# A change to a kernel

A Trainium2 kernel in Tile for eight cores. Each change is traced through the code before it is run; then its result is given, and at the end why.

## The inputs

From the reference program:

~~~python
kernel_name = 'mk_flamingo_gated_d1_seqx_r4_3d1d4a'
~~~

The reference program's inputs, by name, type and shape, before any split over the cores:

~~~text
x: bfloat16 [8, 512, 256]
ctx_1024: bfloat16 [8, 512, 256]
g_xattn: bfloat16 [1]
g_ffn: bfloat16 [1]
L0_xattn_w_q: bfloat16 [256, 256]
L0_xattn_b_q: bfloat16 [256]
L0_xattn_w_k: bfloat16 [256, 256]
L0_xattn_b_k: bfloat16 [256]
L0_xattn_w_v: bfloat16 [256, 256]
L0_xattn_b_v: bfloat16 [256]
L0_xattn_w_o: bfloat16 [256, 256]
L0_xattn_b_o: bfloat16 [256]
L0_ffn_gate_w: bfloat16 [8, 256]
L0_ffn_expert_w: bfloat16 [8, 256, 256]
~~~

## The kernel

This version passes the check below.

~~~python
import numpy as np
import ml_dtypes
import concourse.bass as bass
import concourse.tile as tile
from concourse import mybir
from concourse.libnrt import (
    PhysicalAddress,
    get_dma_mask_from_physical,
    logical_to_physical_core_id,
)
BF = mybir.dt.bfloat16
F32 = mybir.dt.float32
ALU = mybir.AluOpType
ACT = mybir.ActivationFunctionType
AX = mybir.AxisListType
ET = mybir.EngineType
BIG = -1.0e30
def input_shard_spec():
    return {
        "x": (("core_a", "core_b", "hbm"), None, None),
        "ctx_1024": (("core_a", "core_b", "hbm"), None, None),
    }
def _constants():
    ident = np.eye(128, dtype=np.float32)
    maskl = np.zeros((128, 2, 2, 64), np.float32)
    maskr = np.zeros((128, 2, 64), np.float32)
    for r in range(128):
        for half in range(2):
            k = 32 * half + r % 32
            maskl[r, half, :, k] = 1.0
            maskr[r, half, :k] = BIG
    par = np.zeros((128, 2), np.float32)
    for r in range(128):
        par[r, (r // 16) % 2] = 1.0
    sel = np.zeros((128, 8, 128), np.float32)
    for e in range(8):
        sel[e, e, :] = 1.0
    parts = [ident, maskl.reshape(128, 256), maskr.reshape(128, 128), np.full((128, 64), 1 / 128.0, np.float32), sel.reshape(128, 1024), par]
    return np.concatenate(parts, axis=1).astype(ml_dtypes.bfloat16)
def kernel(tc, ins, outs):
    nc = tc.nc
    out = outs[0]
    groups = [list(range(8))]
    table = nc.inline_tensor(_constants(), name="consts_tab")
    with (
        tc.sbuf_pool(name="const", bufs=1) as cp,
        tc.sbuf_pool(name="work", bufs=2) as wp,
        tc.sbuf_pool(name="pp", bufs=6) as pp,
        tc.psum_pool(name="ps", bufs=4) as ps_s,
        tc.psum_pool(name="po", bufs=1) as ps_o,
        tc.psum_pool(name="pm", bufs=1) as ps_m,
    ):
        nct = 128 + 256 + 128 + 64 + 1024 + 2
        consts = cp.tile([128, nct], BF, name="consts")
        x_sb = cp.tile([128, 4, 256], BF, name="x_sb")
        c_sb = cp.tile([128, 4, 256], BF, name="c_sb")
        nc.sync.dma_start(out=x_sb[:], in_=ins["x"][0].rearrange("(j p) d -> p j d", p=128))
        nc.scalar.dma_start(out=c_sb[:], in_=ins["ctx_1024"][0].rearrange("(j p) d -> p j d", p=128))
        nc.sync.dma_start(out=consts[:], in_=table[:])
        w_sb = {}
        for i, n in enumerate(("w_q", "w_k", "w_v", "w_o")):
            t = cp.tile([128, 2, 256], BF, name="sb_" + n)
            eng = (nc.scalar, nc.sync)[i % 2]
            eng.dma_start(out=t[:], in_=ins["L0_xattn_" + n][:].rearrange("(c p) n -> p c n", p=128))
            w_sb[n] = t
        bqk = cp.tile([128, 2, 2], BF, name="bqk")
        nc.gpsimd.dma_start(out=bqk[:, 0, :], in_=ins["L0_xattn_b_q"][:].rearrange("(c p) -> p c", p=128))
        nc.gpsimd.dma_start(out=bqk[:, 1, :], in_=ins["L0_xattn_b_k"][:].rearrange("(c p) -> p c", p=128))
        bvo = cp.tile([128, 2, 256], BF, name="bvo")
        nc.gpsimd.dma_start(out=bvo[:, 0, :], in_=ins["L0_xattn_b_v"][:].partition_broadcast(128))
        nc.gpsimd.dma_start(out=bvo[:, 1, :], in_=ins["L0_xattn_b_o"][:].partition_broadcast(128))
        gg = cp.tile([128, 2], BF, name="gg")
        nc.gpsimd.dma_start(out=gg[:, 0:1], in_=ins["g_xattn"][:].partition_broadcast(128))
        nc.gpsimd.dma_start(out=gg[:, 1:2], in_=ins["g_ffn"][:].partition_broadcast(128))
        gw = cp.tile([8, 256], BF, name="gw")
        nc.gpsimd.dma_start(out=gw[:], in_=ins["L0_ffn_gate_w"][:])
        we = cp.tile([128, 8, 2, 256], BF, name="we")
        for e in range(0, 8, 2):
            nc.sync.dma_start(out=we[:, e : e + 2], in_=ins["L0_ffn_expert_w"][e : e + 2].rearrange("e (c p) h -> p e c h", p=128))
        o = 0
        ident = consts[:, o : o + 128]; o += 128
        maskl = consts[:, o : o + 256].rearrange("p (a k) -> p a k", a=2); o += 256
        maskr = consts[:, o : o + 128].rearrange("p (a k) -> p a k", a=2); o += 128
        c128 = consts[:, o : o + 64]; o += 64
        sel = consts[:, o : o + 1024].rearrange("p (e m) -> p e m", e=8); o += 1024
        par = consts[:, o : o + 2]
        nc.scalar.preload_act_table_set("natural_log_exp_and_others")
        bqkf = cp.tile([128, 2, 2], F32, name="bqkf")
        nc.vector.tensor_copy(out=bqkf[:], in_=bqk[:])
        parf = cp.tile([128, 2], F32, name="parf")
        nc.vector.tensor_copy(out=parf[:], in_=par)
        epsc = cp.tile([128, 1], F32, name="epsc")
        nc.vector.memset(epsc[:], 1e-5)
        tg = cp.tile([128, 2], F32, name="tg")
        nc.scalar.activation(out=tg[:], in_=gg[:], func=ACT.Exp, scale=2.0)
        nc.vector.tensor_scalar(out=tg[:], in0=tg[:], scalar1=1.0, scalar2=None, op0=ALU.add)
        nc.vector.reciprocal(out=tg[:], in_=tg[:])
        nc.vector.tensor_scalar(out=tg[:], in0=tg[:], scalar1=-2.0, scalar2=1.0, op0=ALU.mult, op1=ALU.add)
        wvp = cp.tile([128, 2, 2, 8, 2, 16], BF, name="wvp")
        bvp = cp.tile([128, 2, 8, 2, 16], BF, name="bvp")
        nc.gpsimd.memset(wvp[:], 0.0)
        nc.gpsimd.memset(bvp[:], 0.0)
        for pr in range(2):
            nc.gpsimd.tensor_copy(
                out=wvp[:, :, pr, :, pr, :],
                in_=w_sb["w_v"][:].rearrange("p c (a b d) -> p c a b d", a=8, b=2)[:, :, :, pr, :],
            )
            nc.gpsimd.tensor_copy(
                out=bvp[:, pr, :, pr, :],
                in_=bvo[:, 0, :].rearrange("p (a b d) -> p a b d", a=8, b=2)[:, :, pr, :],
            )
        xb = cp.tile([128, 4, 256], F32, name="xb")
        tbo = cp.tile([128, 256], F32, name="tbo")
        nc.gpsimd.tensor_scalar(out=tbo[:], in0=bvo[:, 1, :], scalar1=tg[:, 0:1], scalar2=None, op0=ALU.mult)
        for j in range(4):
            nc.gpsimd.tensor_tensor(out=xb[:, j, :], in0=x_sb[:, j, :], in1=tbo[:], op=ALU.add)
        def layer_norm_stats(src, n, tag):
            mv = wp.tile([128, n, 2], F32, name="mv" + tag)
            for j in range(n):
                st = wp.tile([128, 6], F32, name="st" + tag)
                nc.vector.bn_stats(out=st[:], in_=src[j])
                nc.vector.bn_aggr(out=mv[:, j, :], in_=st[:])
            rs = wp.tile([128, n], F32, name="rs" + tag)
            nc.scalar.activation(out=rs[:], in_=mv[:, :, 1], func=ACT.Ln, bias=epsc[:])
            nc.scalar.activation(out=rs[:], in_=rs[:], func=ACT.Exp, scale=-0.5)
            return mv, rs
        def transpose8(src, dst):
            pt = ps_m.tile([128, 2, 512], BF, name="pt")
            for j in range(4):
                for kc in range(2):
                    nc.tensor.transpose(pt[:, kc, 128 * j : 128 * j + 128], src[:, j, 128 * kc : 128 * kc + 128], ident)
            nc.scalar.copy(out=dst[:], in_=pt[:])
        cT = cp.tile([128, 2, 512], BF, name="cT")
        transpose8(c_sb, cT)
        mv, rs = layer_norm_stats([x_sb[:, j, :] for j in range(4)], 4, "a")
        xn = cp.tile([128, 4, 256], BF, name="xn")
        for j in range(4):
            nc.vector.tensor_scalar(out=xn[:, j, :], in0=x_sb[:, j, :], scalar1=mv[:, j, 0:1], scalar2=rs[:, j : j + 1], op0=ALU.subtract, op1=ALU.mult)
        xT = cp.tile([128, 2, 512], BF, name="xT")
        transpose8(xn, xT)
        QT, KT2 = [], []
        for hc in range(2):
            pk = ps_s.tile([128, 512], F32, name="s")
            for kc in range(2):
                nc.tensor.matmul(pk[:], lhsT=w_sb["w_k"][:, kc, 128 * hc : 128 * hc + 128], rhs=cT[:, kc, :], start=kc == 0, stop=kc == 1)
            kt = cp.tile([128, 512], BF, name=f"kt{hc}")
            nc.scalar.activation(out=kt[:], in_=pk[:], func=ACT.Identity, bias=bqkf[:, 1, hc : hc + 1])
            k2 = cp.tile([128, 8, 2, 64], BF, name=f"k2{hc}")
            for pr in range(2):
                nc.vector.tensor_scalar(out=k2[:, :, pr, :], in0=kt[:].rearrange("p (c k) -> p c k", c=8), scalar1=parf[:, pr : pr + 1], scalar2=None, op0=ALU.mult)
            KT2.append(k2)
        for hc in range(2):
            pq = ps_s.tile([128, 512], F32, name="s")
            for kc in range(2):
                nc.tensor.matmul(pq[:], lhsT=w_sb["w_q"][:, kc, 128 * hc : 128 * hc + 128], rhs=xT[:, kc, :], start=kc == 0, stop=kc == 1)
            q = cp.tile([128, 512], BF, name=f"q{hc}")
            nc.vector.tensor_scalar(out=q[:], in0=pq[:], scalar1=bqkf[:, 0, hc : hc + 1], scalar2=None, op0=ALU.add)
            QT.append(q)
        gwT = cp.tile([128, 2, 8], BF, name="gwT")
        pg = ps_m.tile([128, 2, 8], BF, name="pt")
        for kc in range(2):
            nc.tensor.transpose(pg[:, kc, :], gw[:, 128 * kc : 128 * kc + 128], ident[0:8, 0:8])
        nc.vector.tensor_copy(out=gwT[:], in_=pg[:])
        weT = cp.tile([128, 8, 2, 256], BF, name="weT")
        def expert_transpose(e):
            pt = ps_m.tile([128, 2, 256], BF, name="pt")
            for hc in range(2):
                for fc in range(2):
                    nc.tensor.transpose(pt[:, hc, 128 * fc : 128 * fc + 128], we[:, e, fc, 128 * hc : 128 * hc + 128], ident)
            nc.vector.tensor_copy(out=weT[:, e], in_=pt[:])
        res = cp.tile([128, 4, 256], BF, name="res")
        recv = cp.tile([128, 8, 4, 256], BF, name="recv")
        coll = tc.collective(replica_groups=groups, shared_outs=[recv[:]], sems=4)
        cc = coll.__enter__()
        O = [ps_o.tile([128, 512], F32, name=f"o{hc}") for hc in range(2)]
        def attend(c):
            n = 512 - 64 * c
            pv = ps_m.tile([128, 256], F32, name="pv")
            for pr in range(2):
                dst = pv[64 * pr : 64 * pr + 64, :]
                for kc in range(2):
                    nc.tensor.matmul(dst, lhsT=cT[:, kc, 64 * c : 64 * c + 64], rhs=wvp[:, kc, pr], start=kc == 0, stop=False)
                nc.tensor.matmul(dst, lhsT=c128, rhs=bvp[:, pr], start=False, stop=True)
            z = wp.tile([128, 8], F32, name="z")
            P = []
            for hc in range(2):
                for p in range(4):
                    r = slice(32 * p, 32 * p + 32)
                    s = ps_s.tile([128, 512], F32, name="s")
                    nc.tensor.matmul(s[:, 0:n], lhsT=KT2[hc][r, c], rhs=QT[hc][r, 64 * c :], start=True, stop=False)
                    for half in range(2):
                        nc.tensor.matmul(s[:, 0:64], lhsT=maskl[r, half, :], rhs=maskr[r, half, :], start=False, stop=half == 1)
                    pe = pp.tile([128, 512], BF, name="pe", bufs=18)
                    nc.scalar.activation(out=pe[:, 0:n], in_=s[:, 0:n], func=ACT.Exp, scale=0.25, accum_out=z[:, 4 * hc + p : 4 * hc + p + 1])
                    P.append(pe)
            rz = wp.tile([128, 8], F32, name="rz")
            nc.vector.reciprocal(out=rz[:], in_=z[:])
            vp = wp.tile([128, 8, 32], BF, name="vp")
            nc.vector.tensor_tensor(out=vp[:], in0=pv[:].rearrange("p (a d) -> p a d", a=8), in1=rz[:].unsqueeze(2).broadcast_to([128, 8, 32]), op=ALU.mult)
            for hc in range(2):
                for p in range(4):
                    r = slice(32 * p, 32 * p + 32)
                    nc.tensor.matmul(O[hc][r, 64 * c :], lhsT=vp[:, 4 * hc + p, :], rhs=P[4 * hc + p][:, 0:n], start=c == 0, stop=c == 7, skip_group_check=True, tile_position=(0, 32 * p))
        def finish(j):
            tsl = slice(128 * j, 128 * j + 128)
            ot = wp.tile([128, 2, 128], BF, name="ot")
            for hc in range(2):
                nc.vector.tensor_copy(out=ot[:, hc, :], in_=O[hc][:, tsl])
            pa = ps_m.tile([128, 256], F32, name="pv")
            for hc in range(2):
                nc.tensor.matmul(pa[:], lhsT=ot[:, hc, :], rhs=w_sb["w_o"][:, hc, :], start=hc == 0, stop=hc == 1)
            x1 = wp.tile([128, 256], F32, name="x1")
            nc.vector.scalar_tensor_tensor(out=x1[:], in0=pa[:], scalar=tg[:, 0:1], in1=xb[:, j, :], op0=ALU.mult, op1=ALU.add)
            mv, rs = layer_norm_stats([x1[:]], 1, "b")
            y = wp.tile([128, 256], BF, name="y")
            nc.vector.tensor_scalar(out=y[:], in0=x1[:], scalar1=mv[:, 0, 0:1], scalar2=rs[:, 0:1], op0=ALU.subtract, op1=ALU.mult)
            py = ps_m.tile([128, 2, 128], BF, name="pt")
            for kc in range(2):
                nc.tensor.transpose(py[:, kc, :], y[:, 128 * kc : 128 * kc + 128], ident)
            yT = wp.tile([128, 2, 128], BF, name="yT")
            nc.vector.tensor_copy(out=yT[:], in_=py[:])
            psc = ps_m.tile([128, 8], F32, name="pt")
            for kc in range(2):
                nc.tensor.matmul(psc[:], lhsT=yT[:, kc, :], rhs=gwT[:, kc, :], start=kc == 0, stop=kc == 1)
            sc = wp.tile([128, 8], F32, name="sc")
            nc.vector.tensor_copy(out=sc[:], in_=psc[:])
            mx = wp.tile([128, 1], F32, name="mx")
            nc.vector.tensor_reduce(out=mx[:], in_=sc[:], axis=AX.X, op=ALU.max)
            oh = wp.tile([128, 8], BF, name="oh")
            nc.vector.tensor_scalar(out=oh[:], in0=sc[:], scalar1=mx[:, 0:1], scalar2=None, op0=ALU.is_ge)
            pot = ps_m.tile([8, 128], BF, name="pt")
            nc.tensor.transpose(pot[:], oh[:], ident)
            ohT = wp.tile([8, 128], BF, name="ohT")
            nc.vector.tensor_copy(out=ohT[:], in_=pot[:])
            ym = wp.tile([128, 8, 2, 128], BF, name="ym")
            for half in range(2):
                pb = ps_m.tile([128, 4, 128], F32, name="pt")
                for e in range(4):
                    nc.tensor.matmul(pb[:, e, :], lhsT=sel[0:8, 4 * half + e, :], rhs=ohT[:], start=True, stop=True)
                ob = wp.tile([128, 4, 128], BF, name="ob")
                nc.scalar.copy(out=ob[:], in_=pb[:])
                for kc in range(2):
                    nc.vector.tensor_tensor(
                        out=ym[:, 4 * half : 4 * half + 4, kc, :],
                        in0=ob[:],
                        in1=yT[:, kc, :].unsqueeze(1).broadcast_to([128, 4, 128]),
                        op=ALU.mult,
                    )
            pf = ps_m.tile([128, 256], F32, name="pv")
            for e in range(8):
                for kc in range(2):
                    nc.tensor.matmul(pf[:], lhsT=ym[:, e, kc, :], rhs=weT[:, e, kc, :], start=e == 0 and kc == 0, stop=False, skip_group_check=True)
            for kc in range(2):
                nc.tensor.matmul(pf[:, 128 * kc : 128 * kc + 128], lhsT=yT[:, kc, :], rhs=ident, start=False, stop=True, skip_group_check=True)
            nc.vector.scalar_tensor_tensor(out=res[:, j, :], in0=pf[:], scalar=tg[:, 1:2], in1=x1[:], op0=ALU.mult, op1=ALU.add)
        def send(j):
            for arm in tc.SwitchCoreId([ET.Pool], n=128):
                rank = arm.logical % 8
                root = logical_to_physical_core_id(arm.logical - rank, arm.node_id_4, trn_type="TRN2")
                if rank:
                    pa = PhysicalAddress.from_phys(root, node_id=arm.node_id_4)
                    cc.remote_dma(
                        recv[:, rank, j, :],
                        res[:, j, :],
                        remote_sem=cc.sems[j],
                        pid=pa.pnc,
                        routing_id=pa.rid,
                        dma_engine_mask=get_dma_mask_from_physical(int(arm) % 128, root),
                    )
                else:
                    cc.wait_entry_barrier(synchronizes=[recv[:]])
                    inc = 0
                    for r in range(1, 8):
                        src = logical_to_physical_core_id(arm.logical + r, arm.node_id_4, trn_type="TRN2")
                        inc += bin(get_dma_mask_from_physical(src, int(arm) % 128)).count("1")
                    cc.wait_inc(cc.sems[j], inc, acquire=[recv[:]])
                    dst = out[:].rearrange("b (j p) d -> j p b d", p=128)[j]
                    nc.gpsimd.dma_start(out=dst[:, 1:8, :], in_=recv[:, 1:8, j, :])
                    nc.gpsimd.dma_start(out=dst[:, 0, :], in_=res[:, j, :])
        for c in range(8):
            attend(c)
            if c == 1:
                for e in range(8):
                    expert_transpose(e)
            if c % 2 == 1:
                finish(c // 2)
                send(c // 2)
        coll.__exit__(None, None, None)
~~~

## The check

Each version is built for the chip and then run in the instruction-level simulator with its race detector on. The run must end, and the outputs must be finite and agree with the reference within bounds. A version can fail by a data race, a semaphore race, a deadlock, NaN or inf, wrong values, a read of memory that it has not written, or a refusal by the build. The simulator fills memory that was never written with NaN and refuses most reads of bytes that still belong to an earlier tile. Tile gives a tile its slot at its first write; tiles of one tag take their slots in the order in which the code first writes them, while other ready work may be reordered; a deadlock over slots is found when the kernel is built.

## Change 1, to the kernel above

~~~diff
--- before.py
+++ after.py
@@ -21,7 +21,6 @@
         "ctx_1024": (("core_a", "core_b", "hbm"), None, None),
     }
 def _constants():
-    ident = np.eye(128, dtype=np.float32)
     maskl = np.zeros((128, 2, 2, 64), np.float32)
     maskr = np.zeros((128, 2, 64), np.float32)
     for r in range(128):
@@ -30,229 +29,311 @@
             maskl[r, half, :, k] = 1.0
             maskr[r, half, :k] = BIG
     par = np.zeros((128, 2), np.float32)
+    pm = np.zeros((128, 2), np.float32)
     for r in range(128):
         par[r, (r // 16) % 2] = 1.0
-    sel = np.zeros((128, 8, 128), np.float32)
-    for e in range(8):
-        sel[e, e, :] = 1.0
-    parts = [ident, maskl.reshape(128, 256), maskr.reshape(128, 128), np.full((128, 64), 1 / 128.0, np.float32), sel.reshape(128, 1024), par]
+        pm[r, r // 64] = 1.0
+    rev = np.broadcast_to(8.0 - np.arange(8, dtype=np.float32), (128, 8))
+    parts = [maskl.reshape(128, 256), maskr.reshape(128, 128), np.full((128, 128), 1 / 128.0, np.float32), rev, pm, par]
     return np.concatenate(parts, axis=1).astype(ml_dtypes.bfloat16)
 def kernel(tc, ins, outs):
     nc = tc.nc
     out = outs[0]
     groups = [list(range(8))]
-    table = nc.inline_tensor(_constants(), name="consts_tab")
+    consts_np = _constants()
+    nct = consts_np.shape[1]
+    table = nc.inline_tensor(consts_np, name="consts_tab")
+    pe, act, dve, pool, sp = nc.tensor, nc.scalar, nc.vector, nc.gpsimd, nc.sync
     with (
         tc.sbuf_pool(name="const", bufs=1) as cp,
         tc.sbuf_pool(name="work", bufs=2) as wp,
-        tc.sbuf_pool(name="pp", bufs=6) as pp,
+        tc.sbuf_pool(name="pp", bufs=18) as pp,
         tc.psum_pool(name="ps", bufs=4) as ps_s,
         tc.psum_pool(name="po", bufs=1) as ps_o,
         tc.psum_pool(name="pm", bufs=1) as ps_m,
+        tc.manual_schedule(engines={ET.PE, ET.Activation, ET.DVE, ET.Pool, ET.SP}),
     ):
-        nct = 128 + 256 + 128 + 64 + 1024 + 2
+        ident = cp.tile([128, 128], BF, name="ident")
+        pool.memset(ident[:], 1.0)
+        pool.affine_select(out=ident[:], in_=ident[:], pattern=[[-1, 128]], compare_op=ALU.is_equal, fill=0.0, base=0, channel_multiplier=1)
+        epsc = cp.tile([128, 1], F32, name="epsc")
+        dve.memset(epsc[:], 1e-5)
         consts = cp.tile([128, nct], BF, name="consts")
         x_sb = cp.tile([128, 4, 256], BF, name="x_sb")
         c_sb = cp.tile([128, 4, 256], BF, name="c_sb")
-        nc.sync.dma_start(out=x_sb[:], in_=ins["x"][0].rearrange("(j p) d -> p j d", p=128))
-        nc.scalar.dma_start(out=c_sb[:], in_=ins["ctx_1024"][0].rearrange("(j p) d -> p j d", p=128))
-        nc.sync.dma_start(out=consts[:], in_=table[:])
+        sp.dma_start(out=x_sb[:], in_=ins["x"][0].rearrange("(j p) d -> p j d", p=128))
+        act.dma_start(out=c_sb[:], in_=ins["ctx_1024"][0].rearrange("(j p) d -> p j d", p=128))
         w_sb = {}
-        for i, n in enumerate(("w_q", "w_k", "w_v", "w_o")):
+        for n, eng in (("w_q", sp), ("w_k", act), ("w_v", sp)):
             t = cp.tile([128, 2, 256], BF, name="sb_" + n)
-            eng = (nc.scalar, nc.sync)[i % 2]
             eng.dma_start(out=t[:], in_=ins["L0_xattn_" + n][:].rearrange("(c p) n -> p c n", p=128))
             w_sb[n] = t
+        act.preload_act_table_set("natural_log_exp_and_others")
+        sp.dma_start(out=consts[:], in_=table[:])
+        wo = cp.tile([128, 2, 256], BF, name="sb_w_o")
+        sp.dma_start(out=wo[:], in_=ins["L0_xattn_w_o"][:].rearrange("(c p) n -> p c n", p=128))
         bqk = cp.tile([128, 2, 2], BF, name="bqk")
-        nc.gpsimd.dma_start(out=bqk[:, 0, :], in_=ins["L0_xattn_b_q"][:].rearrange("(c p) -> p c", p=128))
-        nc.gpsimd.dma_start(out=bqk[:, 1, :], in_=ins["L0_xattn_b_k"][:].rearrange("(c p) -> p c", p=128))
+        pool.dma_start(out=bqk[:, 1, :], in_=ins["L0_xattn_b_k"][:].rearrange("(c p) -> p c", p=128))
+        pool.dma_start(out=bqk[:, 0, :], in_=ins["L0_xattn_b_q"][:].rearrange("(c p) -> p c", p=128))
         bvo = cp.tile([128, 2, 256], BF, name="bvo")
-        nc.gpsimd.dma_start(out=bvo[:, 0, :], in_=ins["L0_xattn_b_v"][:].partition_broadcast(128))
-        nc.gpsimd.dma_start(out=bvo[:, 1, :], in_=ins["L0_xattn_b_o"][:].partition_broadcast(128))
+        pool.dma_start(out=bvo[:, 0, :], in_=ins["L0_xattn_b_v"][:].partition_broadcast(128))
+        pool.dma_start(out=bvo[:, 1, :], in_=ins["L0_xattn_b_o"][:].partition_broadcast(128))
         gg = cp.tile([128, 2], BF, name="gg")
-        nc.gpsimd.dma_start(out=gg[:, 0:1], in_=ins["g_xattn"][:].partition_broadcast(128))
-        nc.gpsimd.dma_start(out=gg[:, 1:2], in_=ins["g_ffn"][:].partition_broadcast(128))
+        pool.dma_start(out=gg[:, 0:1], in_=ins["g_xattn"][:].partition_broadcast(128))
+        pool.dma_start(out=gg[:, 1:2], in_=ins["g_ffn"][:].partition_broadcast(128))
         gw = cp.tile([8, 256], BF, name="gw")
-        nc.gpsimd.dma_start(out=gw[:], in_=ins["L0_ffn_gate_w"][:])
+        pool.dma_start(out=gw[:], in_=ins["L0_ffn_gate_w"][:])
         we = cp.tile([128, 8, 2, 256], BF, name="we")
         for e in range(0, 8, 2):
-            nc.sync.dma_start(out=we[:, e : e + 2], in_=ins["L0_ffn_expert_w"][e : e + 2].rearrange("e (c p) h -> p e c h", p=128))
+            sp.dma_start(out=we[:, e : e + 2], in_=ins["L0_ffn_expert_w"][e : e + 2].rearrange("e (c p) h -> p e c h", p=128))
         o = 0
-        ident = consts[:, o : o + 128]; o += 128
         maskl = consts[:, o : o + 256].rearrange("p (a k) -> p a k", a=2); o += 256
         maskr = consts[:, o : o + 128].rearrange("p (a k) -> p a k", a=2); o += 128
-        c128 = consts[:, o : o + 64]; o += 64
-        sel = consts[:, o : o + 1024].rearrange("p (e m) -> p e m", e=8); o += 1024
-        par = consts[:, o : o + 2]
-        nc.scalar.preload_act_table_set("natural_log_exp_and_others")
+        c128 = consts[:, o : o + 128]; o += 128
+        rev = consts[:, o : o + 8]; o += 8
+        pmask = consts[:, o : o + 2]; o += 2
+        par = consts[:, o : o + 2]; o += 2
+        warm = ps_m.tile([128, 512], F32, name="m2")
+        for i in range(24):
+            pe.matmul(warm[:, 0:128], lhsT=ident[:], rhs=ident[:], start=True, stop=True)
+        mv = cp.tile([128, 4, 2], F32, name="mva")
+        rs = cp.tile([128, 4], F32, name="rsa")
+        for j in range(4):
+            st = wp.tile([128, 6], F32, name="st")
+            dve.bn_stats(out=st[:], in_=x_sb[:, j, :])
+            dve.bn_aggr(out=mv[:, j, :], in_=st[:])
+        cT = cp.tile([128, 2, 512], BF, name="cT")
+        xT = cp.tile([128, 2, 512], BF, name="xT")
+        def transpose8(src, tag):
+            pt = ps_s.tile([128, 2, 512], BF, name="s")
+            for kc in range(2):
+                for j in range(4):
+                    pe.transpose(pt[:, kc, 128 * j : 128 * j + 128], src[:, j, 128 * kc : 128 * kc + 128], ident[:])
+            return pt
+        pt = transpose8(c_sb, "c")
+        act.copy(out=cT[:, 0, :], in_=pt[:, 0, :])
+        act.activation(out=rs[:], in_=mv[:, :, 1], func=ACT.Ln, bias=epsc[:])
+        act.activation(out=rs[:], in_=rs[:], func=ACT.Exp, scale=-0.5)
+        dve.tensor_copy(out=cT[:, 1, :], in_=pt[:, 1, :])
+        cT2 = cp.tile([128, 2, 8, 2, 64], BF, name="cT2")
+        for kc in range(2):
+            pool.tensor_copy(out=cT2[:, kc], in_=cT[:, kc, :].rearrange("p (c k) -> p c k", c=8).unsqueeze(2).broadcast_to([128, 8, 2, 64]))
+        nmr = cp.tile([128, 1], F32, name="nmr")
+        xn = cp.tile([128, 4, 256], BF, name="xn")
         bqkf = cp.tile([128, 2, 2], F32, name="bqkf")
-        nc.vector.tensor_copy(out=bqkf[:], in_=bqk[:])
+        dve.tensor_copy(out=bqkf[:], in_=bqk[:])
         parf = cp.tile([128, 2], F32, name="parf")
-        nc.vector.tensor_copy(out=parf[:], in_=par)
-        epsc = cp.tile([128, 1], F32, name="epsc")
-        nc.vector.memset(epsc[:], 1e-5)
-        tg = cp.tile([128, 2], F32, name="tg")
-        nc.scalar.activation(out=tg[:], in_=gg[:], func=ACT.Exp, scale=2.0)
-        nc.vector.tensor_scalar(out=tg[:], in0=tg[:], scalar1=1.0, scalar2=None, op0=ALU.add)
-        nc.vector.reciprocal(out=tg[:], in_=tg[:])
-        nc.vector.tensor_scalar(out=tg[:], in0=tg[:], scalar1=-2.0, scalar2=1.0, op0=ALU.mult, op1=ALU.add)
-        wvp = cp.tile([128, 2, 2, 8, 2, 16], BF, name="wvp")
-        bvp = cp.tile([128, 2, 8, 2, 16], BF, name="bvp")
-        nc.gpsimd.memset(wvp[:], 0.0)
-        nc.gpsimd.memset(bvp[:], 0.0)
-        for pr in range(2):
-            nc.gpsimd.tensor_copy(
-                out=wvp[:, :, pr, :, pr, :],
-                in_=w_sb["w_v"][:].rearrange("p c (a b d) -> p c a b d", a=8, b=2)[:, :, :, pr, :],
-            )
-            nc.gpsimd.tensor_copy(
-                out=bvp[:, pr, :, pr, :],
-                in_=bvo[:, 0, :].rearrange("p (a b d) -> p a b d", a=8, b=2)[:, :, pr, :],
-            )
-        xb = cp.tile([128, 4, 256], F32, name="xb")
-        tbo = cp.tile([128, 256], F32, name="tbo")
-        nc.gpsimd.tensor_scalar(out=tbo[:], in0=bvo[:, 1, :], scalar1=tg[:, 0:1], scalar2=None, op0=ALU.mult)
-        for j in range(4):
-            nc.gpsimd.tensor_tensor(out=xb[:, j, :], in0=x_sb[:, j, :], in1=tbo[:], op=ALU.add)
-        def layer_norm_stats(src, n, tag):
-            mv = wp.tile([128, n, 2], F32, name="mv" + tag)
-            for j in range(n):
-                st = wp.tile([128, 6], F32, name="st" + tag)
-                nc.vector.bn_stats(out=st[:], in_=src[j])
-                nc.vector.bn_aggr(out=mv[:, j, :], in_=st[:])
-            rs = wp.tile([128, n], F32, name="rs" + tag)
-            nc.scalar.activation(out=rs[:], in_=mv[:, :, 1], func=ACT.Ln, bias=epsc[:])
-            nc.scalar.activation(out=rs[:], in_=rs[:], func=ACT.Exp, scale=-0.5)
-            return mv, rs
-        def transpose8(src, dst):
-            pt = ps_m.tile([128, 2, 512], BF, name="pt")
-            for j in range(4):
-                for kc in range(2):
-                    nc.tensor.transpose(pt[:, kc, 128 * j : 128 * j + 128], src[:, j, 128 * kc : 128 * kc + 128], ident)
-            nc.scalar.copy(out=dst[:], in_=pt[:])
-        cT = cp.tile([128, 2, 512], BF, name="cT")
-        transpose8(c_sb, cT)
-        mv, rs = layer_norm_stats([x_sb[:, j, :] for j in range(4)], 4, "a")
-        xn = cp.tile([128, 4, 256], BF, name="xn")
-        for j in range(4):
-            nc.vector.tensor_scalar(out=xn[:, j, :], in0=x_sb[:, j, :], scalar1=mv[:, j, 0:1], scalar2=rs[:, j : j + 1], op0=ALU.subtract, op1=ALU.mult)
-        xT = cp.tile([128, 2, 512], BF, name="xT")
-        transpose8(xn, xT)
-        QT, KT2 = [], []
+        dve.tensor_scalar(out=nmr[:], in0=mv[:, 3, 0:1], scalar1=rs[:, 3:4], scalar2=-1.0, op0=ALU.mult, op1=ALU.mult)
+        for j in range(3):
+            dve.tensor_scalar(out=xn[:, j, :], in0=x_sb[:, j, :], scalar1=mv[:, j, 0:1], scalar2=rs[:, j : j + 1], op0=ALU.subtract, op1=ALU.mult)
+        act.activation(out=xn[:, 3, :], in_=x_sb[:, 3, :], func=ACT.Identity, scale=rs[:, 3:4], bias=nmr[:])
+        dve.tensor_copy(out=parf[:], in_=par)
+        QT, KT2, kts = [], [], []
         for hc in range(2):
             pk = ps_s.tile([128, 512], F32, name="s")
             for kc in range(2):
-                nc.tensor.matmul(pk[:], lhsT=w_sb["w_k"][:, kc, 128 * hc : 128 * hc + 128], rhs=cT[:, kc, :], start=kc == 0, stop=kc == 1)
+                pe.matmul(pk[:], lhsT=w_sb["w_k"][:, kc, 128 * hc : 128 * hc + 128], rhs=cT[:, kc, :], start=kc == 0, stop=kc == 1)
             kt = cp.tile([128, 512], BF, name=f"kt{hc}")
-            nc.scalar.activation(out=kt[:], in_=pk[:], func=ACT.Identity, bias=bqkf[:, 1, hc : hc + 1])
-            k2 = cp.tile([128, 8, 2, 64], BF, name=f"k2{hc}")
+            act.activation(out=kt[:], in_=pk[:], func=ACT.Identity, bias=bqkf[:, 1, hc : hc + 1])
+            kts.append(kt)
+            KT2.append(cp.tile([128, 8, 2, 64], BF, name=f"k2{hc}"))
+        def mask_keys(hc, c0, c1):
             for pr in range(2):
-                nc.vector.tensor_scalar(out=k2[:, :, pr, :], in0=kt[:].rearrange("p (c k) -> p c k", c=8), scalar1=parf[:, pr : pr + 1], scalar2=None, op0=ALU.mult)
-            KT2.append(k2)
+                dve.tensor_scalar(out=KT2[hc][:, c0:c1, pr, :], in0=kts[hc][:].rearrange("p (c k) -> p c k", c=8)[:, c0:c1], scalar1=parf[:, pr : pr + 1], scalar2=None, op0=ALU.mult)
+        pt = transpose8(xn, "x")
+        act.copy(out=xT[:, 0, :], in_=pt[:, 0, :])
+        dve.tensor_copy(out=xT[:, 1, :], in_=pt[:, 1, :])
+        mask_keys(0, 0, 2)
+        mask_keys(1, 0, 2)
         for hc in range(2):
             pq = ps_s.tile([128, 512], F32, name="s")
             for kc in range(2):
-                nc.tensor.matmul(pq[:], lhsT=w_sb["w_q"][:, kc, 128 * hc : 128 * hc + 128], rhs=xT[:, kc, :], start=kc == 0, stop=kc == 1)
+                pe.matmul(pq[:], lhsT=w_sb["w_q"][:, kc, 128 * hc : 128 * hc + 128], rhs=xT[:, kc, :], start=kc == 0, stop=kc == 1)
             q = cp.tile([128, 512], BF, name=f"q{hc}")
-            nc.vector.tensor_scalar(out=q[:], in0=pq[:], scalar1=bqkf[:, 0, hc : hc + 1], scalar2=None, op0=ALU.add)
+            if hc == 0:
+                act.activation(out=q[:], in_=pq[:], func=ACT.Identity, bias=bqkf[:, 0, hc : hc + 1])
+            else:
+                dve.tensor_scalar(out=q[:], in0=pq[:], scalar1=bqkf[:, 0, hc : hc + 1], scalar2=None, op0=ALU.add)
             QT.append(q)
+        mask_keys(0, 2, 8)
+        mask_keys(1, 2, 8)
+        tg = cp.tile([128, 2], F32, name="tg")
+        act.activation(out=tg[:], in_=gg[:], func=ACT.Exp, scale=2.0)
+        dve.tensor_scalar(out=tg[:], in0=tg[:], scalar1=1.0, scalar2=None, op0=ALU.add)
+        dve.reciprocal(out=tg[:], in_=tg[:])
+        dve.tensor_scalar(out=tg[:], in0=tg[:], scalar1=-2.0, scalar2=1.0, op0=ALU.mult, op1=ALU.add)
+        woc = cp.tile([128, 2, 256], BF, name="woc")
+        mvw = cp.tile([128, 3, 2], F32, name="mvw")
+        for i in range(3):
+            st = wp.tile([128, 6], F32, name="st")
+            dve.bn_stats(out=st[:], in_=wo[:, i, :] if i < 2 else bvo[:, 1, :])
+            dve.bn_aggr(out=mvw[:, i, :], in_=st[:])
+        for i in range(2):
+            dve.tensor_scalar(out=woc[:, i, :], in0=wo[:, i, :], scalar1=mvw[:, i, 0:1], scalar2=tg[:, 0:1], op0=ALU.subtract, op1=ALU.mult)
+        tbo = cp.tile([128, 256], F32, name="tbo")
+        tboc = cp.tile([128, 256], F32, name="tboc")
+        pool.tensor_scalar(out=tbo[:], in0=bvo[:, 1, :], scalar1=tg[:, 0:1], scalar2=None, op0=ALU.mult)
+        pool.tensor_scalar(out=tboc[:], in0=bvo[:, 1, :], scalar1=mvw[:, 2, 0:1], scalar2=tg[:, 0:1], op0=ALU.subtract, op1=ALU.mult)
+        xb = cp.tile([128, 4, 256], F32, name="xb")
+        xbc = cp.tile([128, 4, 256], BF, name="xbc")
+        for j in range(4):
+            pool.tensor_tensor(out=xb[:, j, :], in0=x_sb[:, j, :], in1=tbo[:], op=ALU.add)
+            xt = wp.tile([128, 256], F32, name="xt")
+            pool.tensor_scalar(out=xt[:], in0=x_sb[:, j, :], scalar1=mv[:, j, 0:1], scalar2=None, op0=ALU.subtract)
+            pool.tensor_tensor(out=xbc[:, j, :], in0=xt[:], in1=tboc[:], op=ALU.add)
+        weT = cp.tile([128, 4, 2, 2, 256], BF, name="weT")
+        xbcT = cp.tile([128, 2, 512], BF, name="xbcT")
         gwT = cp.tile([128, 2, 8], BF, name="gwT")
-        pg = ps_m.tile([128, 2, 8], BF, name="pt")
-        for kc in range(2):
-            nc.tensor.transpose(pg[:, kc, :], gw[:, 128 * kc : 128 * kc + 128], ident[0:8, 0:8])
-        nc.vector.tensor_copy(out=gwT[:], in_=pg[:])
-        weT = cp.tile([128, 8, 2, 256], BF, name="weT")
+        wog = cp.tile([128, 2, 8], BF, name="wog")
+        wocT = cp.tile([128, 2, 256], BF, name="wocT")
         def expert_transpose(e):
-            pt = ps_m.tile([128, 2, 256], BF, name="pt")
+            pt = ps_m.tile([128, 2, 256], BF, name="m2")
+            for kc in range(2):
+                for fc in range(2):
+                    pe.transpose(pt[:, kc, 128 * fc : 128 * fc + 128], we[:, e, fc, 128 * kc : 128 * kc + 128], ident[:])
+            dve.tensor_copy(out=weT[:, e % 4, :, e // 4, :], in_=pt[:])
+        def prep_gate():
+            pg = ps_m.tile([128, 2, 8], BF, name="m2")
+            for kc in range(2):
+                pe.transpose(pg[:, kc, :], gw[:, 128 * kc : 128 * kc + 128], ident[0:8, 0:8])
+            dve.tensor_copy(out=gwT[:], in_=pg[:])
+        def prep_wo():
+            pw = ps_m.tile([128, 2, 256], BF, name="m2")
+            for fc in range(2):
+                for hc in range(2):
+                    pe.transpose(pw[:, fc, 128 * hc : 128 * hc + 128], woc[:, hc, 128 * fc : 128 * fc + 128], ident[:])
+            dve.tensor_copy(out=wocT[:], in_=pw[:])
+        def prep_wog():
+            pg = ps_m.tile([128, 2, 8], F32, name="m2")
             for hc in range(2):
                 for fc in range(2):
-                    nc.tensor.transpose(pt[:, hc, 128 * fc : 128 * fc + 128], we[:, e, fc, 128 * hc : 128 * hc + 128], ident)
-            nc.vector.tensor_copy(out=weT[:, e], in_=pt[:])
+                    pe.matmul(pg[:, hc, :], lhsT=wocT[:, fc, 128 * hc : 128 * hc + 128], rhs=gwT[:, fc, :], start=fc == 0, stop=fc == 1)
+            dve.tensor_copy(out=wog[:], in_=pg[:])
+        def prep_xbc(half):
+            px = ps_m.tile([128, 2, 256], BF, name="m2")
+            for kc in range(2):
+                for jj in range(2):
+                    pe.transpose(px[:, kc, 128 * jj : 128 * jj + 128], xbc[:, 2 * half + jj, 128 * kc : 128 * kc + 128], ident[:])
+            dve.tensor_copy(out=xbcT[:, :, 256 * half : 256 * half + 256], in_=px[:])
         res = cp.tile([128, 4, 256], BF, name="res")
         recv = cp.tile([128, 8, 4, 256], BF, name="recv")
         coll = tc.collective(replica_groups=groups, shared_outs=[recv[:]], sems=4)
         cc = coll.__enter__()
         O = [ps_o.tile([128, 512], F32, name=f"o{hc}") for hc in range(2)]
-        def attend(c):
+        S, P, Z, PV, VP = {}, {}, {}, {}, {}
+        M1 = ps_m.tile([128, 512], F32, name="m1")
+        def values(c):
+            PV[c] = M1[:, 0:256]
+            for kc in range(2):
+                pe.matmul(PV[c], lhsT=cT2[:, kc, c, :, :].rearrange("p a k -> p (a k)"), rhs=w_sb["w_v"][:, kc, :], start=kc == 0, stop=False)
+            pe.matmul(PV[c], lhsT=c128, rhs=bvo[:, 0, :], start=False, stop=True)
+        def qk(c, g):
             n = 512 - 64 * c
-            pv = ps_m.tile([128, 256], F32, name="pv")
-            for pr in range(2):
-                dst = pv[64 * pr : 64 * pr + 64, :]
-                for kc in range(2):
-                    nc.tensor.matmul(dst, lhsT=cT[:, kc, 64 * c : 64 * c + 64], rhs=wvp[:, kc, pr], start=kc == 0, stop=False)
-                nc.tensor.matmul(dst, lhsT=c128, rhs=bvp[:, pr], start=False, stop=True)
-            z = wp.tile([128, 8], F32, name="z")
-            P = []
+            hc = g // 2
+            ps = [2 * (g % 2), 2 * (g % 2) + 1]
+            for p in ps:
+                S[p] = ps_s.tile([128, 512], F32, name="s")
+            for p in ps:
+                r = slice(32 * p, 32 * p + 32)
+                pe.matmul(S[p][:, 0:n], lhsT=KT2[hc][r, c], rhs=QT[hc][r, 64 * c :], start=True, stop=False)
+            for half in range(2):
+                for p in ps:
+                    r = slice(32 * p, 32 * p + 32)
+                    pe.matmul(S[p][:, 0:64], lhsT=maskl[r, half, :], rhs=maskr[r, half, :], start=False, stop=half == 1)
+            if g == 0:
+                Z[c] = wp.tile([128, 8], F32, name="z")
+            for p in ps:
+                i = 4 * hc + p
+                P[c, i] = pp.tile([128, 512], BF, name="pe")
+                act.activation(out=P[c, i][:, 0:n], in_=S[p][:, 0:n], func=ACT.Exp, scale=0.25, accum_out=Z[c][:, i : i + 1])
+        def scale_values(c):
+            rz = wp.tile([128, 8], F32, name="rz")
+            dve.reciprocal(out=rz[:], in_=Z[c][:])
+            rzm = wp.tile([128, 8, 2], F32, name="rzm")
+            dve.tensor_tensor(out=rzm[:], in0=rz[:].unsqueeze(2).broadcast_to([128, 8, 2]), in1=pmask.unsqueeze(1).broadcast_to([128, 8, 2]), op=ALU.mult)
+            VP[c] = wp.tile([128, 8, 32], BF, name="vp")
+            dve.tensor_tensor(out=VP[c][:].rearrange("p a (b d) -> p (a b) d", b=2), in0=PV[c].rearrange("p (a d) -> p a d", d=16), in1=rzm[:].rearrange("p a b -> p (a b)").unsqueeze(2).broadcast_to([128, 16, 16]), op=ALU.mult)
+        def av(c, hc):
+            n = 512 - 64 * c
+            for p in range(4):
+                r = slice(32 * p, 32 * p + 32)
+                pe.matmul(O[hc][r, 64 * c :], lhsT=VP[c][:, 4 * hc + p, :], rhs=P[c, 4 * hc + p][:, 0:n], start=c == 0, stop=c == 7, skip_group_check=True, tile_position=(0, 32 * p))
+        T = {}
+        def f_evac(j):
+            tsl = slice(128 * j, 128 * j + 128)
+            T["ot"] = wp.tile([128, 2, 128], BF, name="ot")
             for hc in range(2):
-                for p in range(4):
-                    r = slice(32 * p, 32 * p + 32)
-                    s = ps_s.tile([128, 512], F32, name="s")
-                    nc.tensor.matmul(s[:, 0:n], lhsT=KT2[hc][r, c], rhs=QT[hc][r, 64 * c :], start=True, stop=False)
-                    for half in range(2):
-                        nc.tensor.matmul(s[:, 0:64], lhsT=maskl[r, half, :], rhs=maskr[r, half, :], start=False, stop=half == 1)
-                    pe = pp.tile([128, 512], BF, name="pe", bufs=18)
-                    nc.scalar.activation(out=pe[:, 0:n], in_=s[:, 0:n], func=ACT.Exp, scale=0.25, accum_out=z[:, 4 * hc + p : 4 * hc + p + 1])
-                    P.append(pe)
-            rz = wp.tile([128, 8], F32, name="rz")
-            nc.vector.reciprocal(out=rz[:], in_=z[:])
-            vp = wp.tile([128, 8, 32], BF, name="vp")
-            nc.vector.tensor_tensor(out=vp[:], in0=pv[:].rearrange("p (a d) -> p a d", a=8), in1=rz[:].unsqueeze(2).broadcast_to([128, 8, 32]), op=ALU.mult)
+                dve.tensor_copy(out=T["ot"][:, hc, :], in_=O[hc][:, tsl])
+        def f_proj(j, pool_, tag, ptag):
+            tsl = slice(128 * j, 128 * j + 128)
+            ot = T["ot"]
+            T["sc"] = M1[:, 256:264]
+            T["pa"] = pool_.tile([128, 2, 256], F32, name=tag)
             for hc in range(2):
-                for p in range(4):
-                    r = slice(32 * p, 32 * p + 32)
-                    nc.tensor.matmul(O[hc][r, 64 * c :], lhsT=vp[:, 4 * hc + p, :], rhs=P[4 * hc + p][:, 0:n], start=c == 0, stop=c == 7, skip_group_check=True, tile_position=(0, 32 * p))
-        def finish(j):
+                pe.matmul(T["sc"], lhsT=ot[:, hc, :], rhs=wog[:, hc, :], start=hc == 0, stop=False)
+            for kc in range(2):
+                pe.matmul(T["sc"], lhsT=xbcT[:, kc, tsl], rhs=gwT[:, kc, :], start=False, stop=kc == 1)
+            for fc in range(2):
+                for hc in range(2):
+                    pe.matmul(T["pa"][:, 1, 128 * fc : 128 * fc + 128], lhsT=woc[:, hc, 128 * fc : 128 * fc + 128], rhs=ot[:, hc, :], start=hc == 0, stop=hc == 1)
+            for hc in range(2):
+                pe.matmul(T["pa"][:, 0, :], lhsT=ot[:, hc, :], rhs=wo[:, hc, :], start=hc == 0, stop=hc == 1)
+        def f_gate(j):
             tsl = slice(128 * j, 128 * j + 128)
-            ot = wp.tile([128, 2, 128], BF, name="ot")
-            for hc in range(2):
-                nc.vector.tensor_copy(out=ot[:, hc, :], in_=O[hc][:, tsl])
-            pa = ps_m.tile([128, 256], F32, name="pv")
-            for hc in range(2):
-                nc.tensor.matmul(pa[:], lhsT=ot[:, hc, :], rhs=w_sb["w_o"][:, hc, :], start=hc == 0, stop=hc == 1)
+            mx = wp.tile([128, 1], F32, name="mx")
+            dve.tensor_reduce(out=mx[:], in_=T["sc"], axis=AX.X, op=ALU.max)
+            key = wp.tile([128, 8], F32, name="key")
+            dve.scalar_tensor_tensor(out=key[:], in0=T["sc"], scalar=mx[:, 0:1], in1=rev, op0=ALU.is_ge, op1=ALU.mult)
+            km = wp.tile([128, 1], F32, name="km")
+            dve.tensor_reduce(out=km[:], in_=key[:], axis=AX.X, op=ALU.max)
+            oh = wp.tile([128, 8], BF, name="oh")
+            dve.tensor_scalar(out=oh[:], in0=rev, scalar1=km[:, 0:1], scalar2=None, op0=ALU.is_equal)
+            mb = wp.tile([128, 4], BF, name="mb")
+            dve.tensor_tensor(out=mb[:], in0=oh[:, 0:4], in1=oh[:, 4:8], op=ALU.add)
+            xcT = wp.tile([128, 2, 128], BF, name="xcT")
+            dve.tensor_tensor(out=xcT[:], in0=T["pa"][:, 1, :].rearrange("p (c t) -> p c t", c=2), in1=xbcT[:, :, tsl], op=ALU.add)
             x1 = wp.tile([128, 256], F32, name="x1")
-            nc.vector.scalar_tensor_tensor(out=x1[:], in0=pa[:], scalar=tg[:, 0:1], in1=xb[:, j, :], op0=ALU.mult, op1=ALU.add)
-            mv, rs = layer_norm_stats([x1[:]], 1, "b")
-            y = wp.tile([128, 256], BF, name="y")
-            nc.vector.tensor_scalar(out=y[:], in0=x1[:], scalar1=mv[:, 0, 0:1], scalar2=rs[:, 0:1], op0=ALU.subtract, op1=ALU.mult)
-            py = ps_m.tile([128, 2, 128], BF, name="pt")
-            for kc in range(2):
-                nc.tensor.transpose(py[:, kc, :], y[:, 128 * kc : 128 * kc + 128], ident)
-            yT = wp.tile([128, 2, 128], BF, name="yT")
-            nc.vector.tensor_copy(out=yT[:], in_=py[:])
-            psc = ps_m.tile([128, 8], F32, name="pt")
-            for kc in range(2):
-                nc.tensor.matmul(psc[:], lhsT=yT[:, kc, :], rhs=gwT[:, kc, :], start=kc == 0, stop=kc == 1)
-            sc = wp.tile([128, 8], F32, name="sc")
-            nc.vector.tensor_copy(out=sc[:], in_=psc[:])
-            mx = wp.tile([128, 1], F32, name="mx")
-            nc.vector.tensor_reduce(out=mx[:], in_=sc[:], axis=AX.X, op=ALU.max)
-            oh = wp.tile([128, 8], BF, name="oh")
-            nc.vector.tensor_scalar(out=oh[:], in0=sc[:], scalar1=mx[:, 0:1], scalar2=None, op0=ALU.is_ge)
-            pot = ps_m.tile([8, 128], BF, name="pt")
-            nc.tensor.transpose(pot[:], oh[:], ident)
-            ohT = wp.tile([8, 128], BF, name="ohT")
-            nc.vector.tensor_copy(out=ohT[:], in_=pot[:])
-            ym = wp.tile([128, 8, 2, 128], BF, name="ym")
-            for half in range(2):
-                pb = ps_m.tile([128, 4, 128], F32, name="pt")
-                for e in range(4):
-                    nc.tensor.matmul(pb[:, e, :], lhsT=sel[0:8, 4 * half + e, :], rhs=ohT[:], start=True, stop=True)
-                ob = wp.tile([128, 4, 128], BF, name="ob")
-                nc.scalar.copy(out=ob[:], in_=pb[:])
-                for kc in range(2):
-                    nc.vector.tensor_tensor(
-                        out=ym[:, 4 * half : 4 * half + 4, kc, :],
-                        in0=ob[:],
-                        in1=yT[:, kc, :].unsqueeze(1).broadcast_to([128, 4, 128]),
-                        op=ALU.mult,
-                    )
-            pf = ps_m.tile([128, 256], F32, name="pv")
-            for e in range(8):
-                for kc in range(2):
-                    nc.tensor.matmul(pf[:], lhsT=ym[:, e, kc, :], rhs=weT[:, e, kc, :], start=e == 0 and kc == 0, stop=False, skip_group_check=True)
-            for kc in range(2):
-                nc.tensor.matmul(pf[:, 128 * kc : 128 * kc + 128], lhsT=yT[:, kc, :], rhs=ident, start=False, stop=True, skip_group_check=True)
-            nc.vector.scalar_tensor_tensor(out=res[:, j, :], in0=pf[:], scalar=tg[:, 1:2], in1=x1[:], op0=ALU.mult, op1=ALU.add)
+            dve.scalar_tensor_tensor(out=x1[:], in0=T["pa"][:, 0, :], scalar=tg[:, 0:1], in1=xb[:, j, :], op0=ALU.mult, op1=ALU.add)
+            T["km"], T["mb"], T["xcT"], T["x1"] = km, mb, xcT, x1
+        def f_bcast(j, pool_, tag):
+            T["pb"] = pool_.tile([128, 4, 128], F32, name=tag)
+            for b in range(4):
+                pe.matmul(T["pb"][:, b, :], lhsT=T["mb"][:, b : b + 1].broadcast_to([128, 128]), rhs=ident[:], start=True, stop=True)
+        def f_stats(j):
+            st = wp.tile([128, 6], F32, name="st")
+            dve.bn_stats(out=st[:], in_=T["x1"][:])
+            m2 = wp.tile([128, 2], F32, name="m2v")
+            dve.bn_aggr(out=m2[:], in_=st[:])
+            r = wp.tile([128, 1], F32, name="r")
+            act.activation(out=r[:], in_=m2[:, 1:2], func=ACT.Ln, bias=epsc[:])
+            act.activation(out=r[:], in_=r[:], func=ACT.Exp, scale=-0.5)
+            s = wp.tile([128, 4], F32, name="s4")
+            pool.tensor_scalar(out=s[:, 0:1], in0=r[:], scalar1=tg[:, 1:2], scalar2=None, op0=ALU.mult)
+            pool.tensor_scalar(out=s[:, 1:2], in0=s[:, 0:1], scalar1=1.0, scalar2=None, op0=ALU.add)
+            pool.tensor_scalar(out=s[:, 2:3], in0=s[:, 0:1], scalar1=m2[:, 0:1], scalar2=-1.0, op0=ALU.mult, op1=ALU.mult)
+            sa = wp.tile([128, 2], F32, name="sa")
+            pool.tensor_scalar(out=sa[:, 0:1], in0=T["km"][:], scalar1=4.5, scalar2=s[:, 0:1], op0=ALU.is_ge, op1=ALU.mult)
+            pool.tensor_tensor(out=sa[:, 1:2], in0=s[:, 0:1], in1=sa[:, 0:1], op=ALU.subtract)
+            xy = wp.tile([128, 256], F32, name="xy")
+            pool.tensor_scalar(out=xy[:], in0=T["x1"][:], scalar1=s[:, 1:2], scalar2=s[:, 2:3], op0=ALU.mult, op1=ALU.add)
+            T["sa"], T["xy"] = sa, xy
+        def f_mask(j):
+            ob = wp.tile([128, 4, 128], BF, name="ob")
+            act.copy(out=ob[:], in_=T["pb"][:])
+            ym = wp.tile([128, 2, 4, 128], BF, name="ym")
+            for kc in range(2):
+                dve.tensor_tensor(out=ym[:, kc], in0=ob[:], in1=T["xcT"][:, kc, :].unsqueeze(1).broadcast_to([128, 4, 128]), op=ALU.mult)
+            T["ym"] = ym
+        def f_moe(j, part, pool_, tag):
+            if part == 0:
+                T["pu"] = pool_.tile([128, 2, 256], F32, name=tag)
+            kc, b0 = part // 2, 2 * (part % 2)
+            for b in (b0, b0 + 1):
+                pe.matmul(T["pu"][:], lhsT=T["ym"][:, kc, b, :], rhs=weT[:, b, kc], start=kc == 0 and b == 0, stop=kc == 1 and b == 3)
+        def f_out(j):
+            t = wp.tile([128, 256], F32, name="t")
+            dve.scalar_tensor_tensor(out=t[:], in0=T["pu"][:, 0, :], scalar=T["sa"][:, 0:1], in1=T["xy"][:], op0=ALU.mult, op1=ALU.add)
+            dve.scalar_tensor_tensor(out=res[:, j, :], in0=T["pu"][:, 1, :], scalar=T["sa"][:, 1:2], in1=t[:], op0=ALU.mult, op1=ALU.add)
         def send(j):
             for arm in tc.SwitchCoreId([ET.Pool], n=128):
                 rank = arm.logical % 8
@@ -275,14 +356,58 @@
                         inc += bin(get_dma_mask_from_physical(src, int(arm) % 128)).count("1")
                     cc.wait_inc(cc.sems[j], inc, acquire=[recv[:]])
                     dst = out[:].rearrange("b (j p) d -> j p b d", p=128)[j]
-                    nc.gpsimd.dma_start(out=dst[:, 1:8, :], in_=recv[:, 1:8, j, :])
-                    nc.gpsimd.dma_start(out=dst[:, 0, :], in_=res[:, j, :])
+                    pool.dma_start(out=dst[:, 1:8, :], in_=recv[:, 1:8, j, :])
+            sp.dma_start(out=out[0, 128 * j : 128 * j + 128, :], in_=res[:, j, :])
+        fill = {}
+        def at(c, g, f, *a):
+            fill.setdefault((c, g), []).append(lambda: f(*a))
+        values(0)
+        at(0, 0, prep_gate)
+        for i in range(8):
+            at(0 if i < 3 else 1, i + 1 if i < 3 else (i - 3) % 4, expert_transpose, i)
+        at(1, 2, prep_wo); at(1, 3, prep_wog)
+        at(1, 3, prep_xbc, 0); at(2, 0, prep_xbc, 1)
+        for c in range(7):
+            at(c + 1, 0, scale_values, c)
+            at(c + 1, 1, av, c, 0)
+            at(c + 1, 1, av, c, 1)
+            at(c + 1, 1, values, c + 1)
+        for j in range(3):
+            c = 2 * j + 2
+            at(c, 2, f_evac, j)
+            at(c, 2, f_proj, j, ps_m, "m2", None) if False else None
+            at(c, 3, f_proj, j, ps_m, "m2", None)
+            at(c, 3, f_gate, j)
+            at(c + 1, 0, f_bcast, j, ps_m, "m2")
+            at(c + 1, 0, f_stats, j)
+            at(c + 1, 1, f_mask, j)
+            at(c + 1, 2, f_moe, j, 0, ps_m, "m2")
+            at(c + 1, 3, f_moe, j, 1, ps_m, "m2")
+            if c + 2 < 8:
+                at(c + 2, 0, f_moe, j, 2, ps_m, "m2")
+                at(c + 2, 1, f_moe, j, 3, ps_m, "m2")
+                at(c + 2, 1, f_out, j)
+                at(c + 2, 1, send, j)
         for c in range(8):
-            attend(c)
-            if c == 1:
-                for e in range(8):
-                    expert_transpose(e)
-            if c % 2 == 1:
-                finish(c // 2)
-                send(c // 2)
+            for g in range(4):
+                qk(c, g)
+                for f in fill.get((c, g), []):
+                    f()
+        f_moe(2, 2, ps_m, "m2")
+        f_moe(2, 3, ps_m, "m2")
+        f_out(2)
+        send(2)
+        scale_values(7)
+        av(7, 0)
+        av(7, 1)
+        f_evac(3)
+        f_proj(3, ps_s, "s", "s")
+        f_gate(3)
+        f_bcast(3, ps_s, "s")
+        f_stats(3)
+        f_mask(3)
+        for i in range(4):
+            f_moe(3, i, ps_s, "s")
+        f_out(3)
+        send(3)
         coll.__exit__(None, None, None)
~~~

### Trace

1. The hunks in order.
   - `_constants` drops `ident` and `sel`; adds `rev` and `pm`, and widens c128 to 128 columns.
   - Setup: `tc.manual_schedule` over five engines; `ident` built on Pool; tags "m1" and "m2" replace "pt" and "pv"; 24 warm matmuls.
   - The first LayerNorm, `cT2`, K/Q and `mask_keys` are split over engines.
   - `woc`, `tboc`, `xbc`, `wog` and the transposes `weT`, `wocT`, `xbcT` are new or reshaped.
   - `attend` splits into `values`, `qk`, `scale_values`, `av`; `finish` into the `f_*` stages on dict `T`.
   - `send` moves the slot-0 store to SP, outside the switch. A `fill` table sets the order.

2. Constants. The parts are 256+128+128+8+2+2 = 524 columns, and the slices advance by 256, 128, 128, 8, 2, 2 in the same order. `ident` is ones, then `affine_select` keeps p - i == 0 and fills 0.0. It is written before the warm matmuls that read it. Names agree.

3. PSUM banks. "s" takes four, "o0" and "o1" two, "m1" and "m2" one each: eight. Every "s" and "m2" tile is at most 2 KiB (`[128, 2, 512]` BF, `[128, 2, 256]` F32). It fits exactly.

4. With one "m2" slot and fixed engine order, does any tile start before its predecessor's last read in code order?
   - At (0,0) `prep_gate`; at (0,1..3) experts 0-2; at (1,0) experts 3 and 7; (1,1) to (1,3) experts 4-6. Each copies out before returning.
   - `prep_wo` at (1,2), `prep_wog` and `prep_xbc(0)` at (1,3), `prep_xbc(1)` at (2,0) do the same.
   - j=0: `pa` at (2,3) is read by `f_gate` there; `pb` at (3,0) is read by `f_mask` at (3,1); `pu` from (3,2) to `f_out` at (4,1). The next `pa` is at (4,3).
   - j=2: parts 0 and 1 at (7,2) and (7,3), the rest after the loop; j=3 uses "s", where pa, pb and pu come one after another.
   No overlap, so the slot order forms no cycle.

5. Other rotating tiles. `Z[c]` is written from (c,0) and read by `scale_values(c)` after `qk(c+1,0)`; two are live and "z" has two. `P`: 8 of chunk c plus 4 of c+1 before `av(c)`, 12 of 18. `T` entries of j end at (c+2,1), before `f_evac(j+1)` at (c+2,2). Sufficient.

6. M1 holds PV in columns 0:256 and `sc` in 256:264. Does one group's start damage the other? The Trainium skill's PSUM page says a first matmul clears written bits of the whole bank, not data, and a lost partial sum needs two open groups. `values(2)` at (2,1) issues all three matmuls, last `stop=True`; `sc` at (2,3) issues its four in a row. PV[2] is then read at (3,0) with its data intact. In `pa`, three groups likewise run one after another. Neither group is open when the other starts.

7. Does `values(c+1)` overwrite PV before its reader? `scale_values(c)` is at (c+1,0), `values(c+1)` at (c+1,1), and Tile tracks the write after read on M1. `f_gate` reads `sc` at (c,3), before the following `values`. ACT and DVE both read `pt` of `transpose8`; that same-bank pair is serialized by Tile's dependencies. Ordered.

8. Row tiles. `qk` interleaves matmuls on rows 32p of two p's. The PSUM page warns of different row tiles into one bank; `S[p]` is a separate tile, hence bank, for each p. The `av` matmuls are K=128 column tiles on separate quadrants. That closes it.

9. Attention values. `cT2` repeats 64 keys twice, so both row halves of PV hold the same V. `rzm` is rz times `pm[r, r//64]`, so rows 0-63 keep b=0 and rows 64-127 keep b=1: the zeros the old `wvp` supplied. Bias: 128 rows of 1/128 times bv sum to bv.

10. Gate and experts. `woc` is (wo - row mean)·tg0 and `xbc` is x - mean + tg0·(bo - mean bo), so `xcT` is x1 minus its mean, transposed. Dropping the positive rstd leaves the argmax unchanged. `rev` is 8 - e; `km >= 4.5` means e ≤ 3; `mb` marks e % 4; `weT[:, e % 4, :, e // 4, :]` puts experts 0-3 in `pu[:, 0]`. `s0` = rstd·tg1, and `xy` = x1·(1+s0) - s0·mean = x1 + tg1·y. The old formula results, with new bf16 roundings in `wog` and `xbcT` where `y` was rounded before. Near-tied scores could pick another expert; the lines show no larger error than the old path.

11. `f_bcast`: lhsT is `mb[:, b:b+1]` with a zero step, giving out[m, n] = mb[n, b]. The TensorE page's column-step range for fast weight load covers zero. Pool's new operations touch SBUF only. DVE's PSUM instructions have one PSUM tensor each: `sc` with `rev`, `pa` with `xbcT`, `pu` with `xy`. Legal as printed.

12. First-write check. `KT2` chunks 0-1 are masked before Q, chunks 2-7 before the first `qk`. `wog`, `xbcT` and `gwT` are written by (2,0), first read at (2,3). All eight `weT` blocks exist by (1,3), first read at (3,2). `nmr` precedes the ACT normalisation of block 3. Nothing is unwritten.

13. `send`. The root's Pool waits on peers, but no peer waits on the root's later Pool work, so the f_stats operations queued behind it only wait. The SP store now runs on all cores, writing `out[0, ...]`; on the root it is the former slot 0 and disjoint from slots 1:8. Would other cores collide with it? Each kernel indexes its own `outs[0]`; the printed lines show no sharing of the output between cores.

14. Forecast: no fault is found. The riskiest new access is PV and `sc` sharing M1, closed by each group issuing whole between the other's groups and by `scale_values(c)` preceding `values(c+1)`. Residual doubt lies in gate rounding, the unconditional SP store and builder acceptance of the zero-step weights. A pass is expected.

Verdict before the run: it passes the check (chance of passing: 81 in 100).

### Result

The version passed the check.

## Why change 1 passed

A near version deadlocked:

~~~text
concourse.bass_interp.DeadlockException: Deadlock detected!
Tile m1_577 (needed by I-579, InstMatmult from kernel.py::272) is waiting for a slot of tag 'm1' (without tag= or offset=, a tile's tag is its name) of pool 'pm' (bufs=1); all of that tag's slots are held by m1_546.
If the tiles on a line above must be live at the same time, raise bufs= for their tag or give some of them another tag.
Core 0, ins I-580, InstMatmult from kernel.py::272 deadlocked waiting for instruction I-579, InstMatmult from kernel.py::272 to start in instruction I-580
[cut]
~~~

From that version to this one (the hunks that bear on the fault; one other is left out):

~~~diff
--- before.py
+++ after.py
@@ -222,9 +222,10 @@
         O = [ps_o.tile([128, 512], F32, name=f"o{hc}") for hc in range(2)]
         S, P, Z, PV, VP = {}, {}, {}, {}, {}
+        M1 = ps_m.tile([128, 512], F32, name="m1")
         def values(c):
-            PV[c] = ps_m.tile([128, 256], F32, name="m1")
-            for kc in range(2):
-                pe.matmul(PV[c][:], lhsT=cT2[:, kc, c, :, :].rearrange("p a k -> p (a k)"), rhs=w_sb["w_v"][:, kc, :], start=kc == 0, stop=False)
-            pe.matmul(PV[c][:], lhsT=c128, rhs=bvo[:, 0, :], start=False, stop=True)
+            PV[c] = M1[:, 0:256]
+            for kc in range(2):
+                pe.matmul(PV[c], lhsT=cT2[:, kc, c, :, :].rearrange("p a k -> p (a k)"), rhs=w_sb["w_v"][:, kc, :], start=kc == 0, stop=False)
+            pe.matmul(PV[c], lhsT=c128, rhs=bvo[:, 0, :], start=False, stop=True)
         def qk(c, g):
             n = 512 - 64 * c
@@ -252,5 +253,5 @@
             dve.tensor_tensor(out=rzm[:], in0=rz[:].unsqueeze(2).broadcast_to([128, 8, 2]), in1=pmask.unsqueeze(1).broadcast_to([128, 8, 2]), op=ALU.mult)
             VP[c] = wp.tile([128, 8, 32], BF, name="vp")
-            dve.tensor_tensor(out=VP[c][:].rearrange("p a (b d) -> p (a b) d", b=2), in0=PV[c][:].rearrange("p (a d) -> p a d", d=16), in1=rzm[:].rearrange("p a b -> p (a b)").unsqueeze(2).broadcast_to([128, 16, 16]), op=ALU.mult)
+            dve.tensor_tensor(out=VP[c][:].rearrange("p a (b d) -> p (a b) d", b=2), in0=PV[c].rearrange("p (a d) -> p a d", d=16), in1=rzm[:].rearrange("p a b -> p (a b)").unsqueeze(2).broadcast_to([128, 16, 16]), op=ALU.mult)
         def av(c, hc):
             n = 512 - 64 * c
@@ -267,10 +268,10 @@
             tsl = slice(128 * j, 128 * j + 128)
             ot = T["ot"]
-            T["sc"] = ps_m.tile([128, 8], F32, name="m1") if ptag is None else ps_s.tile([128, 8], F32, name=ptag)
+            T["sc"] = M1[:, 256:264]
             T["pa"] = pool_.tile([128, 2, 256], F32, name=tag)
             for hc in range(2):
-                pe.matmul(T["sc"][:], lhsT=ot[:, hc, :], rhs=wog[:, hc, :], start=hc == 0, stop=False)
-            for kc in range(2):
-                pe.matmul(T["sc"][:], lhsT=xbcT[:, kc, tsl], rhs=gwT[:, kc, :], start=False, stop=kc == 1)
+                pe.matmul(T["sc"], lhsT=ot[:, hc, :], rhs=wog[:, hc, :], start=hc == 0, stop=False)
+            for kc in range(2):
+                pe.matmul(T["sc"], lhsT=xbcT[:, kc, tsl], rhs=gwT[:, kc, :], start=False, stop=kc == 1)
             for fc in range(2):
                 for hc in range(2):
~~~

The place most likely to break was the single "m1" slot of pool `pm` (bufs=1). In the near version `values(c)` made a new "m1" tile for each chunk, and `f_proj` could make another for the scores. At (2,1) `values(2)` runs before `scale_values(2)`, which reads PV[2] only at (3,0). Between them, at (2,3), `f_proj(0)` had to write its own "m1" tile while PV[2] still needed the slot. Under `tc.manual_schedule` each engine keeps its code order. On DVE `scale_values(2)`, the reader that would free the slot, stands behind `f_gate(0)`, which waits for the blocked score matmuls on PE.

The message says that tile m1_577, needed by a matmul at line 272, waits for a slot of tag 'm1' held by m1_546. It names no variables, but by the header of the last hunk, line 272 of the near version is the matmul into `T["sc"][:]`, so m1_577 is a score tile. The "m1" tile that the code writes before the first score tile is PV[2].

The line that keeps it right is `M1 = ps_m.tile([128, 512], F32, name="m1")`, with `PV[c] = M1[:, 0:256]` and `T["sc"] = M1[:, 256:264]`: one tile, disjoint columns, no second allocation. The slot rule comes from the message. Sharing the bank is sound because each accumulation group finishes before the next starts on PE; the Trainium skill's PSUM page says a group's first matmul clears written bits, not data, so PV[2] survives.

On a chip. No chip run of this version is shown, and a pass in the simulator leaves that open.

The trace in hindsight. The forecast was right. Step 6 decided it: the value and score groups share M1 without being open together, and step 7 closed the overwrite of PV. Step 4 did not trace "m1"; the near failure's tag was settled by step 6's single tile. One detail of step 12 is false: `gwT` is first read by `prep_wog` at (1,3), not at (2,3). It does no harm, since `prep_gate` writes `gwT` at (0,0). Step 13 rests on unseen sharing of the output between cores, and step 14 left acceptance of the zero-step weights open; the pass settles both for the checker, along with the gate rounding doubt of step 10 within its bounds.

To carry over. When a manually scheduled kernel puts two values on a one-slot PSUM tag, check whether the second is first written before the first's last read in code order; if they share one tile instead, check that no two of their accumulation groups that both start are open together in the same bank and quadrant.
